# A change to a kernel

A Trainium2 kernel in raw Bass. Each change is traced through the code before it is run; then its result is given, and at the end why.

## The inputs

The reference program's inputs, by name, type and shape:

~~~text
x: float32 [64, 32, 512]
condB_codebook: float32 [64]
itok_Bx16_0_63: int32 [64, 16]
itok_B_207_1644: int32 [64]
L0_cond_weight: float32 [512, 512]
L0_cond_scale_log: float32 [512, 4, 1]
L0_cond_lora_A: float32 [64, 512]
L0_cond_lora_B: float32 [512, 64]
L1_cond_Wq: float32 [4096, 512]
L1_cond_Wk: float32 [1024, 512]
L1_cond_Wv: float32 [1024, 512]
L1_cond_Wo: float32 [512, 4096]
L1_cond_q_norm_w: float32 [128]
L1_cond_k_norm_w: float32 [128]
L1_cond_k_cache: float32 [64, 32, 8, 128]
L1_cond_v_cache: float32 [64, 32, 8, 128]
~~~

## The kernel

This version passes the check below. Parts that the changes do not touch are left out, as marked.

~~~python
import concourse.bass as bass
from concourse import mybir
from concourse.alu_op_type import AluOpType as ALU
from contextlib import ExitStack
ACT = mybir.ActivationFunctionType
AX = mybir.AxisListType
F32 = mybir.dt.float32
F16 = mybir.dt.float16
BF16 = mybir.dt.bfloat16
I32 = mybir.dt.int32
U32 = mybir.dt.uint32
P = 128
B, S, HID = 64, 32, 512
D, HQ, HK = 128, 32, 8
REP = HQ // HK
PAGES, PSIZE, NPP = 64, 32, 16
L = NPP * PSIZE
NKEY = L + S
TILES = B * S // P
BPT = P // S
HALVES = 2
KVH = HK // HALVES
QHH = KVH * REP
IC = HID // P
CH = L // P
# ... lines 26 to 30 left out
NORMED = [0, 1, 3, 4, 5]
QUERY_GROUPS = len(NORMED) - 1
PPC = P // PSIZE
PCOL = KVH * 2 * PSIZE
# ... lines 35 to 40 left out
NUM_CHUNK = 8
PASSES = [(c, a, b) for c in range(IC) for a, b in ((0, 0), (0, 1), (1, 0))]
NPASS = len(PASSES)
FIRST_PLAN = dict(
    proj={2 * k + 2 + i: (k, i) for k in range(GROUPS) for i in range(2)},
    squares={2 * k + 3: k for k in NORMED}, scale={2 * k + 4: k for k in NORMED},
    rope={2 * k + 4: k for k in NORMED}, add={2 * k + 5: k for k in NORMED},
    turn={2 * k + 5: k for k in NORMED}, turned={2 * k + 6: k for k in NORMED}, values=7)
TILE_PLAN = dict(
    proj={0: [(0, 0, 8)], 1: [(0, 8, 12), (1, 0, 4)], 2: [(1, 4, 12)], 3: [(2, 0, 8)], 4: [(2, 8, 12)],
          5: [(3, 0, 6)], 6: [(3, 6, 12)], 7: [(4, 0, 6)], 8: [(4, 6, 12)], 9: [(5, 0, 6)], 10: [(5, 6, 12)]},
    squares={1: 0, 3: 1, 6: 3, 8: 4, 10: 5}, values=5, values_low=6, keys_low=6,
    root={2: 0, 4: 1, 7: 3, 9: 4, 11: 5}, scale={2: 0, 4: 1, 7: 3, 9: 4, 11: 5},
    rope={3: 0, 5: 1, 8: 3, 10: 4, 12: 5}, add={4: 0, 6: 1, 9: 3, 11: 4, 13: 5},
# ... lines 55 to 62 left out
ALL_TILES = HALVES * TILES
ROUND = 1.5 * 2.0 ** 23
LORA_SCALE = 32.0 / 64.0
def build(nc, x, codebook, block_table, seqlens, weight, scale_log, lora_A, lora_B,
# ... lines 67 to 72 left out
    kT_d = nc.dram_tensor("keys_transposed", (HALVES * PAGES, D, PCOL), F16).ap()
    v_d = nc.dram_tensor("values_split", (PAGES * PSIZE * HALVES, 2 * KVH * D), F16).ap()
    xT_d = nc.dram_tensor("x1_transposed", (TILES, P, IC * 2 * P), F16).ap()
    rope_d = nc.dram_tensor("rope_table", (TILES, P, ROPE), F32).ap()
    page_d = nc.dram_tensor("page_numbers", (HALVES * B * NPP,), I32).ap()
    wd_d = nc.dram_tensor("weights_split", (GROUPS + KVH, P, 4, 2 * HID), F16).ap()
    page_row = page_d.rearrange("(o n) -> o n", o=1)
    vn_d = nc.dram_tensor("new_values", (2, 2, P, KVH * D), F16).ap()
    mask_d = nc.dram_tensor("mask_rows", (B, L), BF16).ap()
    ctx = ExitStack()
    with ctx:
# ... lines 84 to 95 left out
        pages = sb("pages", [P, 2 * NPP * PCOL + 2 * CH * PROW], F16)
        pages3 = sb("pages3", [P, NPP * PCOL], F16)
        kT = [m.rearrange("p (a h l n) -> p a h l n", a=NPP, h=KVH, l=2) for m in (pages[:, 0:NPP * PCOL], pages[:, NPP * PCOL:2 * NPP * PCOL], pages3[:, :])]
        vS = pages[:, 2 * NPP * PCOL:].rearrange("p (b c l n) -> p b c l n", b=2, c=CH, l=2)
# ... lines 100 to 118 left out
        NB4 = B * CH
        rows = sb("rows", [P, HALVES * NB4], U32)
        page_no = sb("page_no", [1, 2 * NUM_CHUNK * NPP], I32)
# ... lines 122 to 126 left out
        expo = small[:, 4:8]
        var = [small[:, 8:12], small[:, 12:16]]
        rstd = [small[:, 16:20], small[:, 20:24]]
        Sp = pb("Sp", [P, 2 * 512], F32)
        Op = pb("Op", [P, 512], F32)
        PTp = pb("PTp", [P, 512], F32)
        WOp = pb("WOp", [P, 512], F32)
        TRp = pb("TRp", [P, 512], F32)
        PR = pb("PR", [P, 2, 512], F32)
        block_sems = {n: sem(n) for n in (
            "loaded", "codebook_loaded", "tables_loaded", "positions", "angles", "abs_done", "trig_done", "table_part", "table_done", "bank_summed", "weff_turned", "weff_hi", "weff_lo", "const_done", "chain_v", "chain_g", "chain_a", "pe_done", "evac_hi", "evac_lo", "jump_turned", "x_first", "stage_first", "stage_loaded_0", "stage_loaded_1",
            "table_loaded", "wsrc_loaded_0", "wsrc_loaded_1", "w_turned", "w_hi", "w_lo", "w_stored", "w_moved", "wo_part",
            "wt_loaded_0", "wt_loaded_1", "wt_loaded_2", "wt_loaded_3", "wt_loaded_4", "wt_loaded_5", "wot_loaded_0", "wot_loaded_1", "wot_loaded_2", "wot_loaded_3", "x_loaded_0", "x_loaded_1", "x_loaded_2", "x_loaded_3", "xa_done", "xa_hi", "xa_lo", "mm_done", "x1_done", "xb_done", "xb_hi", "xb_lo", "table_stored",
            "k_loaded_0", "k_loaded_1", "k_loaded_2", "v_loaded_0", "v_loaded_1", "numbers_loaded",
# ... lines 141 to 147 stand in the diff
        G = type("G", (), block_sems)
        x_loaded = [G.x_loaded_0, G.x_loaded_1, G.x_loaded_2, G.x_loaded_3]
        stage_loaded = [G.stage_loaded_0, G.stage_loaded_1]
        wsrc_loaded = [G.wsrc_loaded_0, G.wsrc_loaded_1]
        wt_loaded = [G.wt_loaded_0, G.wt_loaded_1, G.wt_loaded_2, G.wt_loaded_3, G.wt_loaded_4, G.wt_loaded_5]
        wot_loaded = [G.wot_loaded_0, G.wot_loaded_1, G.wot_loaded_2, G.wot_loaded_3]
        rows_paired = [G.rows_paired_0, G.rows_paired_1]
        mask_loaded = [G.mask_loaded_0, G.mask_loaded_1]
        v5_loaded = [G.v5_loaded_0, G.v5_loaded_1]
        k_loaded, v_loaded = [G.k_loaded_0, G.k_loaded_1, G.k_loaded_2], [G.v_loaded_0, G.v_loaded_1]
        nums = sorted(s.num if hasattr(s, "num") else int(s) for s in sem_numbers)
        x1_stored = [sem("x1_stored_0"), sem("x1_stored_1")]
        xT_stored = [sem("xT_stored_0"), sem("xT_stored_1")]
        kept = sorted(s.num if hasattr(s, "num") else int(s) for s in x1_stored + xT_stored)
        assert kept == list(range(nums[-1] + 1, nums[-1] + 5))
        def clear(stores_too=True):
            nc.all_engine_barrier(sems_to_clear=range(nums[0], (kept if stores_too else nums)[-1] + 1))
        big = Wt[:, :].bitcast(F32)
        wgt = big[:, 0:2048]
        delta = big[:, 2048:4096]
        norm = big[:, 4096:6144]
        acc = big[:, 6144:8192]
        tmp = big[:, 8192:12288]
# ... lines 171 to 177 stand in the diff
        slog = scr[:, 1920:1936]
        ifreq = scr[:, 1936:2000]
        cbc = scr[0:63, 2000:2002]
        lBT = scr[0:64, 2048:2560]
        cb, thr, lo, hi, wne = (scr[:, 2560 + 64 * i:2624 + 64 * i] for i in range(5))
        seqf, wq_b, wk_b, stacked = scr[:, 2880:2944], scr[:, 7168:7296], scr[:, 8064:8192], scr[:, 3392:3584]
        tiny = scr[:, 2944:3008]
        es = [scr[:, 3008 + 16 * i:3024 + 16 * i] for i in range(6)]
        thr2, jump2, jump2_lo = (scr[:, 3264 + 32 * i:3296 + 32 * i] for i in range(3))
        jump2_hi = scr[:, 3360:3376].bitcast(F16)
        scale_t, rscale_t = scr[:, 3104:3120], scr[:, 3120:3136]
        eint = scr[:, 3136:3152].bitcast(I32)
        pos = scr[:, 3152:3168]
        piota = scr[:, 3168:3169]
        cmp64 = scr[:, 3200:3264]
        base = tiny[:, 0:1]
        iota_k = scr[:, 7296:7808]
        mask_tab = scr[0:B, 7808:8064].bitcast(BF16)
        seq_col = scr[0:B, 3169:3170].bitcast(I32)
        seq_colf = scr[0:B, 3170:3171]
# ... lines 198 to 200 left out
        ang = scr[:, 4096:5120]
        ak = scr[:, 5120:6144]
        ar = scr[:, 6144:7168]
# ... lines 204 to 214 left out
        pf = pages[:, :].bitcast(F32)
        kin = [pf[:, 0:1024], pf[:, 1024:2048], kTn[:, :, :, :].rearrange("p a b c -> p (a b c)").bitcast(F32)]
        vin = [pf[:, 2048:3072], pf[:, 3072:4096], v5[:, 0, :, :].rearrange("p b n -> p (b n)").bitcast(F32)]
        kst = [pages[:, c0:c0 + 1024].rearrange("p (q h l n) -> p q h l n", q=PPC, h=KVH, l=2) for c0 in (8192, 9216, 14336, 15360)]
        vst = [pages[:, 10240 + 2048 * r:10240 + 2048 * (r + 1)].rearrange("p (f l n) -> p f l n", f=HALVES, l=2) for r in range(2)]
        kin_loaded, vin_loaded = [G.kin_0, G.kin_1, G.kin_2], [G.vin_0, G.vin_1, G.vin_2]
        kst_stored, vst_stored = [G.kst_0, G.kst_1, G.kst_2, G.kst_3], [G.vst_0, G.vst_1]
        q_bank = [Sp[:, 0:512], Sp[:, 512:1024], PR[:, 0, :], PR[:, 1, :]]
        t_bank = [Op[:, :], PTp[:, :], WOp[:, :]]
        OTs = OT[:, :, :, :, :].rearrange("p a b c d -> p (a b c d)")
        weT = OTs[:, 0:4096].rearrange("p (c l n) -> p c l n", c=IC, l=2)
        wq_v = Wq.rearrange("(f g c p) i -> f g p c i", f=HALVES, g=KVH, p=P)
        wk_v = Wk.rearrange("(f c p) i -> f p c i", f=HALVES, p=P)
# ... lines 228 to 233 stand in the diff
            if GROUP_COL[s] == KCOL:
                return wk_v[half]
            return wv_v[half] if GROUP_COL[s] == VCOL else wq_v[half, GROUP_COL[s] // HID]
        def load_stage(sp, half, s):
            sp.dma_start(stage[s % 2], weight_source(half, s)).then_inc(stage_loaded[s % 2], 16)
        xin = OTs[:, 4096:8192].bitcast(F32).rearrange("p (r n) -> p r n", r=4)
        xTs = qT[:, 1, :, :].rearrange("p b c -> p (b c)")
        xTa = [xTs[:, 1024 * i:1024 * (i + 1)].rearrange("p (c l n) -> p c l n", c=IC, l=2) for i in range(2)]
        x1b = [masked[:, 0, 0:HID], masked[:, 1, 0:HID]]
        xTb = [pts[:, i, :, :].rearrange("p l n -> p (l n)").rearrange("p (c l n) -> p c l n", c=IC, l=2) for i in range(2)]
        TPS = TILES
        NC = PAGES // PPC
        NI = NC * HALVES
        with nc.Block() as block:
# ... lines 248 to 250 left out
            def _(sp):
# ... lines 252 to 266 left out
                for dst, src in ((seq_raw, seqlens.rearrange("(o n) -> o n", o=1).to_broadcast([P, B])),
# ... lines 268 to 270 left out
                    sp.dma_start(dst, src).then_inc(G.tables_loaded, 16)
                sp.dma_start(seq_col, seqlens.rearrange("(n o) -> n o", o=1)).then_inc(G.mask_table, 16)
                sp.dma_start(bt_raw, page_list.to_broadcast([P, B * NPP])).then_inc(G.pages_loaded, 16)
                load(1)
                load(2)
                for c in range(NC):
                    for f in range(HALVES):
                        n = HALVES * c + f
                        sp.wait_ge(G.kt_lo, n + 1)
                        sp.dma_start(kT_d[f * PAGES + PPC * c:f * PAGES + PPC * (c + 1), :, :].rearrange("q d x -> d q x"),
                                     kst[n % 4].rearrange("p q h l n -> p q (h l n)")).then_inc(kst_stored[n % 4], 16)
                    sp.wait_ge(G.v_lo, c + 1)
                    sp.wait_ge(G.v_lo_second, c + 1)
                    sp.dma_start(v_d[c * P * HALVES:(c + 1) * P * HALVES, :].rearrange("(p f) x -> p f x", f=HALVES),
# ... lines 285 to 293 stand in the diff
                    sp.wait_ge(done, 16 * NI // 4)
                for done in vst_stored:
                    sp.wait_ge(done, 16 * NC // 2)
                sp.wait_ge(G.mask_stored, 16)
                sp.wait_ge(G.table_stored, 64)
                for t in range(4):
                    sp.dma_start(xin[:, t, :], x_d[t]).then_inc(G.x_first, 16)
                sp.wait_ge(G.pages_stored, 32)
                sp.dma_start(stage[0], weight_source(0, 0)).then_inc(G.stage_first, 16)
                sp.wait_ge(G.x_first, 64)
                sp.wait_ge(G.stage_first, 16)
            @block.tensor
            def _(pe):
                def turn(n):
                    c, f = n // HALVES, n % HALVES
# ... lines 309 to 336 left out
                nc.tensor.matmul(TRp[:, 0:NCB], tiny[0:63, 8:9].to_broadcast([63, P]), ident[0:63, 0:NCB], start=True, stop=True).then_inc(G.jump_turned, 1)
# ... lines 338 to 344 left out
                for step in range(STEPS):
                    phase, j = divmod(step, NP)
# ... lines 347 to 375 left out
            def _(a):
# ... lines 377 to 384 left out
                def values_high(c):
# ... lines 386 to 388 left out
                    nc.scalar.activation(vst[c % 2][:, :, 0, :], vin[c % 3].rearrange("p (f n) -> p f n", f=HALVES), ACT.Copy).then_inc(G.v_hi, 1)
# ... lines 390 to 407 left out
                for i in range(2):
                    cols = slice(i * 2 * HID, (i + 1) * 2 * HID)
                    a.wait_ge(G.norm_done_first, i + 1)
                    nc.scalar.activation(pair_rows[0][0:64, cols], norm[0:64, cols], ACT.Copy).then_inc(G.rows_paired_0, 1)
# ... lines 412 to 416 left out
                for step in range(STEPS):
                    phase, j = divmod(step, NP)
                    if 8 <= step < 24 and step % 4 == 2:
                        half, i = divmod((step - 8) // 4, 2)
                        cols = slice(i * 2 * HID, (i + 1) * 2 * HID)
                        nc.scalar.activation(pair_rows[1][64 * half:64 * half + 64, cols], norm[64:128, cols], ACT.Copy).then_inc(G.rows_paired_1, 1)
# ... lines 423 to 432 left out
                    if step in (47, 50, 56, 59):
# ... lines 434 to 436 left out
                        ts_ = slice(h8 * TILES // 2, (h8 + 1) * TILES // 2)
# ... lines 438 to 453 left out
            def _(v):
                n = [0]
                def link(ins):
                    n[0] += 1
                    ins.then_inc(G.chain_v, 1)
                    v.wait_ge(G.chain_v, n[0])
# ... lines 460 to 463 left out
                def angles(step):
# ... lines 465 to 473 left out
                    if step == 1:
                        m = V.tensor_scalar(ak, ang, 0.15915494309189535, ROUND, ALU.mult, ALU.add)
                    if step == 2:
                        m = V.tensor_scalar(ak, ak, -ROUND, None, ALU.add)
                    if step == 3:
                        m = V.scalar_tensor_tensor(ar, ak, -c1, ang, ALU.mult, ALU.add)
                    if step == 4:
                        m = V.scalar_tensor_tensor(ar, ak, -c2, ar, ALU.mult, ALU.add)
                    if step == 5:
                        m = V.scalar_tensor_tensor(ar, ak, -c3, ar, ALU.mult, ALU.add)
# ... lines 484 to 489 left out
                def tables(step):
# ... lines 491 to 493 left out
                    part = e if not sine else 1 - e
                    wb = (wq_b, wk_b)[w][:, part * hd:(part + 1) * hd].rearrange("p (o n) -> p o n", o=1).to_broadcast([P, TILES, hd])
# ... lines 496 to 503 left out
                V.memset(halfpi, float(3.141592653589793 / 2))
# ... lines 505 to 508 left out
                link(V.tensor_reduce(out=tiny[:, 1:2], in_=cb_raw, op=ALU.max, axis=AX.X, apply_absolute_value=True))
                link(V.tensor_scalar(tiny[:, 2:3], tiny[:, 1:2], 1e-8, None, ALU.max))
                link(V.reciprocal(tiny[:, 3:4], tiny[:, 2:3]))
                link(V.tensor_scalar(cb, cb_raw, tiny[:, 3:4], None, ALU.mult))
                link(V.tensor_scalar(cbc, cbc, tiny[0:63, 3:4], None, ALU.mult))
                link(V.tensor_tensor(thr[:, 0:63], cb[:, 0:63], cb[:, 1:64], ALU.add))
                link(V.tensor_scalar(thr[:, 0:63], thr[:, 0:63], 0.5, None, ALU.mult))
                link(V.tensor_tensor(tiny[0:63, 4:5], cbc[:, 0:1], cbc[:, 1:2], ALU.add))
                link(V.tensor_scalar(tiny[0:63, 4:5], tiny[0:63, 4:5], 0.5, None, ALU.mult))
# ... lines 518 to 531 left out
                tc = tiny[0:63, 4:5]
                link(V.scalar_tensor_tensor(cmp64[0:63, :], lo[0:63, :], tc, wne[0:63, :], ALU.is_equal, ALU.mult, accum_out=tiny[0:63, 5:6]))
                link(V.scalar_tensor_tensor(cmp64[0:63, :], hi[0:63, :], tc, wne[0:63, :], ALU.is_equal, ALU.mult, accum_out=tiny[0:63, 6:7]))
                link(V.tensor_scalar(cmp64[0:63, 0:63], thr[0:63, 0:63], tc, None, ALU.is_equal))
                link(V.tensor_reduce(out=tiny[0:63, 7:8], in_=cmp64[0:63, 0:63], op=ALU.add, axis=AX.X))
                link(V.reciprocal(tiny[0:63, 9:10], tiny[0:63, 7:8]))
                link(V.tensor_tensor(tiny[0:63, 8:9], tiny[0:63, 5:6], tiny[0:63, 6:7], ALU.subtract))
                V.tensor_scalar(tiny[0:63, 8:9], tiny[0:63, 8:9], tiny[0:63, 9:10], None, ALU.mult).then_inc(G.sq_done, 1)
# ... lines 540 to 542 left out
                link(V.tensor_scalar(ek, slog, 1.4426950408889634, ROUND, ALU.mult, ALU.add))
                link(V.tensor_scalar(ek, ek, -ROUND, None, ALU.add))
                link(V.tensor_scalar(ek, ek, -126.0, 127.0, ALU.max, ALU.min))
                link(V.scalar_tensor_tensor(er, ek, -ln2h, slog, ALU.mult, ALU.add))
                link(V.scalar_tensor_tensor(er, ek, -ln2l, er, ALU.mult, ALU.add))
                link(V.tensor_scalar(ep, er, 1.0 / 5040, None, ALU.mult))
                for c in (1.0 / 720, 1.0 / 120, 1.0 / 24, 1.0 / 6, 0.5, 1.0):
                    link(V.scalar_tensor_tensor(ep, ep, c, er, ALU.add, ALU.mult))
                link(V.tensor_scalar(ep, ep, 1.0, None, ALU.add))
                link(V.tensor_scalar(eint, ek, 127.0, float(2 ** 23), ALU.add, ALU.mult))
# ... lines 553 to 557 left out
                for c in range(4):
                    cols = slice(c * HID, (c + 1) * HID)
                    v.wait_ge(G.delta_done, c + 1)
                    V.tensor_tensor(norm[:, cols], wgt[:, cols], delta[:, cols], ALU.add).then_inc(G.norm_sum, 1)
# ... lines 562 to 566 left out
                for c in range(4):
                    cols = slice(c * HID, (c + 1) * HID)
                    v.wait_ge(G.norm_sum, c + 1)
                    m = V.tensor_tensor(norm[:, cols].rearrange("p (g i) -> p g i", i=P), norm[:, cols].rearrange("p (g i) -> p g i", i=P),
# ... lines 571 to 573 left out
                for i in range(2):
                    cols = slice(i * 2 * HID, (i + 1) * 2 * HID)
                    v.wait_ge(G.norm_done_first, i + 1)
                    V.tensor_copy(pair_rows[0][64:128, cols], norm[0:64, cols]).then_inc(G.rows_paired_0, 1)
# ... lines 578 to 581 left out
                for step in range(STEPS):
                    phase, j = divmod(step, NP)
# ... lines 584 to 597 left out
                    if step == 56:
                        v.wait_ge(G.mask_table, 17)
                        V.tensor_scalar(mask_tab, iota_k[0:B, :], seq_colf, NEG, ALU.is_ge, ALU.mult).then_inc(G.mask_table, 1)
# ... lines 601 to 604 left out
                for k in range(4):
# ... lines 606 to 608 left out
                    V.scalar_tensor_tensor(a_, q_bank[k], base, norm[:, c0:c1], ALU.add, ALU.subtract).then_inc(G.weff_chain, 1)
                    v.wait_ge(G.weff_chain, 2 * k + 1)
                    V.tensor_tensor(a_, a_, norm[:, c0:c1], ALU.add).then_inc(G.weff_chain, 1)
                    v.wait_ge(G.weff_chain, 2 * k + 2)
                    for g_ in range(4 * k, 4 * k + 4):
                        group = slice(g_ * P, (g_ + 1) * P)
                        m = V.scalar_tensor_tensor(acc[:, group], acc[:, group], scale_t[:, g_:g_ + 1], delta[:, group], ALU.mult, ALU.add)
                    m.then_inc(G.weff_done, 1)
                    if k >= 1:
                        weff_low(k - 1)
                weff_low(3)
            @block.gpsimd
            def _(g):
                n = [0]
                def link(ins):
                    n[0] += 1
# ... lines 625 to 631 stand in the diff
                                    pattern=[[-1, P]], channel_multiplier=1).then_inc(G.const_done, 1)
                link(Q.memset(negident, 0.0))
                Q.affine_select(out=negident, in_=negident, compare_op=ALU.not_equal, fill=-1.0, base=0,
                                pattern=[[-1, P]], channel_multiplier=1).then_inc(G.const_done, 1)
                link(Q.memset(stacked[:, :], 0.0))
                for i, (c0, first) in enumerate(((0, 0), (0, -64), (P, 0), (P, -64))):
                    m = Q.affine_select(out=stacked[:, c0:c0 + 64], in_=stacked[:, c0:c0 + 64], compare_op=ALU.not_equal, fill=1.0, base=first,
                                        pattern=[[-1, 64]], channel_multiplier=1)
                    if i < 3:
                        link(m)
                    else:
                        m.then_inc(G.const_done, 1)
                link(Q.iota(iota_k[:, :], pattern=[[1, L]], base=0, channel_multiplier=0,
                            allow_small_or_imprecise_dtypes=True))
                for q in range(4):
                    link(Q.iota(piota[32 * q:32 * q + 32, :], pattern=[[0, 1]], base=0, channel_multiplier=1,
                                allow_small_or_imprecise_dtypes=True))
                link(Q.tensor_scalar(tiny[:, 10:11], piota, float(HALVES), 0.0, ALU.mult, ALU.add))
                link(Q.tensor_scalar(tiny[:, 11:12], piota, float(HALVES), 1.0, ALU.mult, ALU.add))
                g.wait_ge(G.tables_loaded, 4 * 16)
                link(Q.tensor_copy(seqf[:, 0:B], seq_raw))
                for q in range(4):
# ... lines 654 to 676 stand in the diff
                                         in_offset=bass.IndirectOffsetOnAxis(ap=rows[:, n * CH + c:n * CH + c + 1], axis=0)).then_inc(v_loaded[n % 2], 16)
        def page_numbers(place):
            return nc.values_load_multi_w_load_instructions(page_no[0:1, place * NPP:(place + 1) * NPP], engines=[mybir.EngineType.SP],
                                                            min_val=0, max_val=HALVES * PAGES - 1,
                                                            skip_runtime_bounds_check_because="the table is bounded to 0 .. PAGES - 1 on the chip before it is stored")[1]
        def load_numbers(sp, chunk):
            first = 2 + chunk * NUM_CHUNK
            n = min(NUM_CHUNK, HALVES * B - first)
            place = chunk % 2 * NUM_CHUNK
            sp.dma_start(page_no[0:1, place * NPP:(place + n) * NPP], page_row[:, first * NPP:(first + n) * NPP]).then_inc(G.numbers_loaded, 16)
        def load_pages(sp, numbers, buf, which=range(NPP)):
            for a_ in which:
                sp.dma_start(kT[buf][:, a_, :, :, :].rearrange("p h l n -> p (h l n)"),
                             kT_d[bass.ds(numbers[a_], 1), :, :].rearrange("o d x -> (o d) x")).then_inc(k_loaded[buf], 16)
        def pages_before(batch):
            return sum(m % KBUFS == batch % KBUFS for m in range(2, batch + 1))
        def load_mask(sp, batch):
            sp.dma_start(mask[:, batch % 2, S:], mask_d[batch % B:batch % B + 1, :].to_broadcast([P, L])).then_inc(mask_loaded[batch % 2], 16)
        def store_new_values(sp, tile):
            sp.dma_start(vn_d[tile % 2].rearrange("l p n -> p l n"), vn[:, :, :]).then_inc(G.vn_stored, 16)
        def load_new_values(sp, tile):
            for place, part in enumerate((0, 1, 0)):
                sp.dma_start(v5[place * S:(place + 1) * S, tile % 2, :, :], vn_d[tile % 2, part].rearrange("(b p) n -> p b n", b=BPT)).then_inc(v5_loaded[tile % 2], 16)
# ... lines 700 to 715 left out
        def piece_dest(p, part):
            return WoT[:, p, part, :] if p < OWN else wdst[:, part, :]
# ... lines 718 to 721 left out
        def weight_dest(k, part):
            s, j = k // 4, k % 4
            return Wp[:, :, part, GROUP_COL[s] + j * P:GROUP_COL[s] + (j + 1) * P]
        def first_block():
# ... lines 726 to 732 left out
            def norm_no(k):
                return NORMED.index(k)
            turn_bank = Sp[:, 512:1024]
            def rotated(k, part):
                if k == 0:
                    return turn_bank.rearrange("p (h n) -> p h n", h=4), kTn[:, 0, part, :].rearrange("p (h n) -> p h n", h=4)
                h = NORMED.index(k) - 1
                dst = qT[:, 0, part, h * HID:(h + 1) * HID].rearrange("p (b r n) -> p b r n", b=BPT, r=REP)
# ... lines 741 to 743 left out
            with nc.Block() as block:
                @block.sync
                def _(sp):
                    sp.dma_start(page_no[0:1, 0:2 * NPP], page_row[:, 0:2 * NPP]).then_inc(G.numbers_loaded, 16)
# ... lines 748 to 752 left out
                    numbers = page_numbers(0)
                    load_pages(sp, numbers, 0)
                    for t in range(4, TPS + 5):
                        if t < TPS + 4:
                            sp.wait_ge(G.x1_done, t - 3)
                        if t < TPS:
                            sp.dma_start(xin[:, t % 4, :], x_d[t]).then_inc(x_loaded[t % 4], 16)
                        if t < TPS + 4:
                            sp.dma_start(out_d[t - 4], x1b[t % 2]).then_inc(x1_stored[t % 2], 16)
                        if t >= 5:
                            sp.wait_ge(G.xb_lo, t - 4)
                            sp.dma_start(xT_d[t - 5], x_turned(t - 5).rearrange("p c l n -> p (c l n)")).then_inc(xT_stored[(t - 5) % 2], 16)
                        if t in (5, 7, 9, 11):
# ... lines 766 to 771 stand in the diff
                        if t == 14:
                            sp.wait_ge(G.vn_stored, 16)
                            load_new_values(sp, 0)
# ... lines 775 to 780 stand in the diff
                        if t == 18:
                            sp.wait_ge(G.proj_done, GROUPS)
                            sp.wait_ge(xT_stored[1], 16)
                            sp.wait_ge(xT_stored[0], 16)
                            load_xT(sp, 1)
                    sp.wait_ge(G.numbers_loaded, 32)
                    for buf in range(2):
                        sp.wait_ge(k_loaded[buf], 16 * NPP)
                        sp.wait_ge(mask_loaded[buf], 16)
                    sp.wait_ge(v5_loaded[0], 3 * 16)
                    sp.wait_ge(G.xT_loaded, 16)
                @block.tensor
                def _(pe):
                    def turn_x(t):
# ... lines 795 to 827 left out
                    def project(k, m0, m1):
                        if m0 == 0:
                            if k == 0:
                                pe.wait_ge(G.xb_lo, 1)
                            if k - 2 in NORMED:
                                pe.wait_ge(G.scaled, norm_no(k - 2) + 1)
                            elif k == 4:
# ... lines 835 to 841 left out
                    def turn_rotated(k):
                        m_ = norm_no(k)
                        pe.wait_ge(G.rope_done, m_ + 1)
# ... lines 845 to 850 left out
                    for t in range(STEPS):
                        first, second = pieces_of(t)
                        if t + 1 < TPS:
                            turn_x(t + 1)
                        if first is not None:
                            turn_weights(first)
                        if t in plan["proj"]:
                            k, part = plan["proj"][t]
                            project(k, 6 * part, 6 * part + 3)
# ... lines 860 to 867 left out
                        if t in plan["proj"]:
                            project(k, 6 * part + 3, 6 * part + 6)
# ... lines 870 to 872 left out
                def _(a):
# ... lines 874 to 886 left out
                    def squares(k):
                        m_ = norm_no(k)
# ... lines 889 to 891 left out
                        if m_ >= 2:
                            a.wait_ge(G.rstd_done, 2 * (m_ - 1))
# ... lines 894 to 897 left out
                    def scale_heads(k):
                        m_ = norm_no(k)
                        a.wait_ge(G.rstd_done, 2 * (m_ + 1))
# ... lines 901 to 907 left out
                    def rotated_high(k):
                        a.wait_ge(G.tr_done, norm_no(k) + 1)
                        src, dst = rotated(k, 0)
                        nc.scalar.activation(dst, src, ACT.Copy).then_inc(G.tr_hi, 1)
                    hi_x(0)
                    for t in range(STEPS):
# ... lines 914 to 924 left out
                        if t in plan["squares"]:
                            squares(plan["squares"][t])
# ... lines 927 to 929 left out
                def _(v):
# ... lines 931 to 937 left out
                    def add_x(t):
# ... lines 939 to 942 left out
                        V.scalar_tensor_tensor(x1b[t % 2], PR[:, t % 2, :], 1.0 / WS, xin[:, t % 4, :], ALU.mult, ALU.add).then_inc(G.x1_done, 1)
# ... lines 944 to 947 left out
                    def rotate(k):
                        m_ = norm_no(k)
# ... lines 950 to 954 left out
                        if m_ >= 1:
                            v.wait_ge(G.rope_done, m_)
# ... lines 957 to 965 left out
                    def rotated_low(k):
                        v.wait_ge(G.tr_hi, norm_no(k) + 1)
                        src, dst = rotated(k, 1)
                        _, high = rotated(k, 0)
                        V.tensor_tensor(dst, src, high, ALU.subtract).then_inc(G.tr_lo, 1)
# ... lines 971 to 991 left out
                def _(g):
                    def root(k):
                        m_ = norm_no(k)
                        g.wait_ge(G.var_done, m_ + 1)
                        nc.gpsimd.tensor_scalar(rstd[m_ % 2], var[m_ % 2], 1.0 / D, EPS * WS * WS, ALU.mult, ALU.add).then_inc(G.rstd_done, 1)
                        g.wait_ge(G.rstd_done, 2 * m_ + 1)
                        nc.gpsimd.tensor_tensor(rstd[m_ % 2], rstd[m_ % 2], expo, ALU.pow).then_inc(G.rstd_done, 1)
                    def add_rotated(k):
                        m_ = norm_no(k)
                        g.wait_ge(G.rope_part, m_ + 1)
                        nc.gpsimd.tensor_tensor(qr[:, m_ % 2, :], qr[:, m_ % 2, :], rs_[:, :], ALU.add).then_inc(G.rope_done, 1)
                    nc.gpsimd.memset(v5[:, :, :, :], 0.0).then_inc(G.v5_zero, 1)
                    g.wait_ge(G.v5_zero, 1)
                    for n in range(2):
                        for c in range(CH):
                            gather(n, c)
                    for t in range(STEPS):
                        if t in plan["add"]:
# ... lines 1010 to 1015 stand in the diff
            clear(stores_too=False)
        def tile_block(tts, proj, wo):
            NT = len(tts)
            NU = UPT * NT
            NB = BPT * NT
            FLUSH = 4
            plan = TILE_PLAN
            slots = [(s, tts[s // UPT], s % UPT) for s in range(UPT * NT)]
            NWO = len(plan["wo"])
            piece_at = {g: p for p, g in enumerate(PIECE_SLOTS)}
            def unit(u):
                tt = tts[u // UPT]
                return tt, (u % UPT) // KVH, u % KVH, (u // KVH) % 2
            def bank(k):
                return PR[:, k % 2, :]
            def norm_no(ti, k):
                return ti * len(NORMED) + NORMED.index(k)
            def turn_no(ti, k):
                return ti * QUERY_GROUPS + NORMED.index(k) - 1
            with nc.Block() as block:
                def rotated(tt, k, part):
                    nt = 1 - tt
                    h = NORMED.index(k) - 1
                    dst = qT[:, nt, part, h * HID:(h + 1) * HID].rearrange("p (b r n) -> p b r n", b=BPT, r=REP)
                    return TRp[:, :].rearrange("p (r b n) -> p b r n", r=REP, b=BPT), dst
                @block.sync
                def _(sp):
# ... lines 1043 to 1057 left out
                    for batch in range(2, NB + 1):
                        past = batch - KBUFS
                        ti, b = divmod(past, BPT)
                        if batch < NB:
                            chunk, place = divmod(batch - 2, NUM_CHUNK)
# ... lines 1063 to 1082 left out
                        if batch < NB:
                            for part in (range(0, 5), range(5, 10), range(10, NPP)):
                                load_pages(sp, numbers, batch % KBUFS, part)
# ... lines 1086 to 1097 left out
                        if b == 2 and ti + 1 < NT:
                            if ti >= 1:
                                sp.wait_ge(G.pv_done, UPT * ti)
                            sp.wait_ge(G.vn_stored, 16 * (ti + 1))
# ... lines 1102 to 1117 left out
                    for buf in range(KBUFS):
                        sp.wait_ge(k_loaded[buf], 16 * NPP * sum(n % KBUFS == buf for n in range(2, NB)))
# ... lines 1120 to 1124 left out
                def _(pe):
                    c5_out = Op[:, P:2 * P]
                    def scores(u):
                        tt, b, h, par = unit(u)
                        n = u // KVH
                        if u % KVH == 0 and n >= 2:
                            pe.wait_ge(k_loaded[n % KBUFS], 16 * NPP * pages_before(n))
# ... lines 1132 to 1137 left out
                        for k, (ql, kl) in enumerate(((0, 0), (0, 1), (1, 0))):
                            nc.tensor.matmul(Sp[:, 512:1024].rearrange("p (a n) -> p a n", a=NPP), qT[:, tt, ql, q0:q0 + P], kT[n % KBUFS][:, :, h, kl, :],
# ... lines 1140 to 1143 left out
                    def turn_probs(u):
# ... lines 1145 to 1147 left out
                        for c in range(CH):
                            m = nc.tensor.transpose(PTp[:, c * P:(c + 1) * P], masked[:, u % 3, S + c * P:S + (c + 1) * P], ident[:, :])
                        m.then_inc(G.pt_done, 1)
                    def turn_new(u):
                        pe.wait_ge(G.n5_done, u + 1)
                        nc.tensor.matmul(c5_out, n5[:, u % 2, :], ident16[:, :], start=True, stop=True).then_inc(G.c5_done, 1)
                    def values(u):
# ... lines 1155 to 1158 left out
                        if u % KVH == 0 and n >= 2:
                            pe.wait_ge(v_loaded[par], 16 * CH * (n // 2))
# ... lines 1161 to 1165 left out
                        pe.wait_ge(G.p5_done, u + 1)
                        k = 0
                        for part, low in ((0, 0), (0, 1), (1, 0)):
                            for c in range(CH):
                                nc.tensor.matmul(o, vS[:, par, c, low, h * D:(h + 1) * D], pts[:, u % 2, part, c * P:(c + 1) * P], start=(k == 0), stop=False)
                                k += 1
                        nc.tensor.matmul(o, v5[:, tt, b, h * D:(h + 1) * D], p5[:, u % 2, :], start=False, stop=True).then_inc(G.pv_done, 1)
                    def project(ti, tt, k, m0, m1):
                        if m0 == 0:
                            if k >= 2 or ti - 1 in proj:
                                before = ti * GROUPS + k - 2
                                tj, kj = divmod(before, GROUPS)
                                if kj == 2:
                                    pe.wait_ge(G.vn_lo, tj + 1)
                                else:
                                    pe.wait_ge(G.scaled, norm_no(tj, kj) + 1)
# ... lines 1182 to 1190 left out
                    def turn_rotated(ti, k, sl):
                        m_ = norm_no(ti, k)
                        pe.wait_ge(G.rope_done, m_ + 1)
# ... lines 1194 to 1205 left out
                    def output(ti, tt, first, last, ready=0):
                        n = wo.index(ti)
                        if first == 0 and n >= 1:
                            pe.wait_ge(G.y_done, n)
                        if ready or first == 0:
                            pe.wait_ge(G.o_lo, ready or UPT * ti)
                        if first == 0 and ti == 1:
                            pe.wait_ge(G.w_lo, OWN)
                        for hq in range(first, last):
# ... lines 1215 to 1253 left out
                def _(a):
                    c5_out = Op[:, P:2 * P]
                    def new_probs(u):
                        a.wait_ge(G.c5_done, u + 1)
                        if u >= 2:
                            a.wait_ge(G.pv_done, u - 1)
                        nc.scalar.activation(p5[:, u % 2, :], c5_out, ACT.Copy).then_inc(G.p5_done, 1)
# ... lines 1261 to 1272 left out
                    def o_high(u):
                        tt, b, h, par = unit(u)
                        a.wait_ge(G.pv_done, u + 1)
                        if u + 1 < NU:
                            a.wait_ge(G.c5_done, u + 2)
# ... lines 1278 to 1281 left out
                    def squares(ti, k):
                        m_ = norm_no(ti, k)
# ... lines 1284 to 1286 left out
                        if m_ >= 2:
                            a.wait_ge(G.rstd_done, 2 * (m_ - 1))
# ... lines 1289 to 1292 left out
                    def scale_heads(ti, k):
                        m_ = norm_no(ti, k)
                        a.wait_ge(G.rstd_done, 2 * (m_ + 1))
# ... lines 1296 to 1301 left out
                    def new_values(ti, tt):
                        a.wait_ge(G.proj_done, ti * GROUPS + 3)
                        if ti >= 1:
                            a.wait_ge(G.vn_stored, 16 * ti)
                        nc.scalar.activation(vn[:, 0, :], bank(2), ACT.Copy, scale=1.0 / WS).then_inc(G.vn_hi, 1)
                    def rotated_high(ti, tt, k):
                        if k == 0:
                            a.wait_ge(G.rope_done, norm_no(ti, k) + 1)
                            if ti >= 1:
                                a.wait_ge(G.keys_turned, 16 * ti)
                            nc.scalar.activation(split[:, 0, :], qr[:, norm_no(ti, k) % 2, :], ACT.Copy).then_inc(G.split_high, 1)
                            return
                        a.wait_ge(G.tr_done, turn_no(ti, k) + 1)
                        src, dst = rotated(tt, k, 0)
                        nc.scalar.activation(dst, src, ACT.Copy).then_inc(G.tr_hi, 1)
# ... lines 1317 to 1326 left out
                    for s, tt, sl in slots:
# ... lines 1328 to 1339 left out
                        if ti in proj:
                            if sl in plan["scale"]:
                                scale_heads(ti, plan["scale"][sl])
                            if sl in plan["squares"]:
                                squares(ti, plan["squares"][sl])
# ... lines 1345 to 1353 left out
                def _(v):
                    V = nc.vector
                    def maxima(u):
# ... lines 1357 to 1365 left out
                        if u >= 3:
                            v.wait_ge(G.pt_done, u - 2)
                            v.wait_ge(G.n5_done, u - 2)
                        V.tensor_tensor_reduce(out=masked[:, u % 3, :], in0=Sp[:, 512 - S:1024], in1=mask[:, par, :], scale=-SCALE, scalar=BIG,
                                               op0=ALU.add, op1=ALU.min, accum_out=nmax[u % 2]).then_inc(G.max_done, 1)
# ... lines 1371 to 1378 left out
                    def o_low(u):
                        tt, b, h, par = unit(u)
                        v.wait_ge(G.o_hi, u + 1)
                        if u + 1 < NU:
                            v.wait_ge(G.p5_done, u + 2)
# ... lines 1384 to 1386 left out
                    def rotate(ti, tt, k):
                        m_ = norm_no(ti, k)
# ... lines 1389 to 1391 left out
                        before, kb = divmod(m_ - 2, len(NORMED))
# ... lines 1393 to 1396 left out
                        if m_ >= 1:
                            v.wait_ge(G.rope_done, m_)
# ... lines 1399 to 1407 left out
                    def rotated_low(ti, tt, k):
                        v.wait_ge(G.tr_hi, turn_no(ti, k) + 1)
                        src, dst = rotated(tt, k, 1)
                        _, high = rotated(tt, k, 0)
                        V.tensor_tensor(dst, src, high, ALU.subtract).then_inc(G.tr_lo, 1)
# ... lines 1413 to 1415 left out
                    def residual(ti):
# ... lines 1417 to 1419 left out
                        V.scalar_tensor_tensor(y[:, :], WOp[:, :], 1.0 / WS, y[:, :], ALU.mult, ALU.add).then_inc(G.y_done, 1)
# ... lines 1421 to 1453 left out
                def _(g):
                    def root(ti, k):
                        m_ = norm_no(ti, k)
                        g.wait_ge(G.var_done, m_ + 1)
                        nc.gpsimd.tensor_scalar(rstd[m_ % 2], var[m_ % 2], 1.0 / D, EPS * WS * WS, ALU.mult, ALU.add).then_inc(G.rstd_done, 1)
                        g.wait_ge(G.rstd_done, 2 * m_ + 1)
                        nc.gpsimd.tensor_tensor(rstd[m_ % 2], rstd[m_ % 2], expo, ALU.pow).then_inc(G.rstd_done, 1)
                    def add_rotated(ti, k):
                        m_ = norm_no(ti, k)
                        g.wait_ge(G.rope_part, m_ + 1)
                        nc.gpsimd.tensor_tensor(qr[:, m_ % 2, :], qr[:, m_ % 2, :], rs_[:, :], ALU.add).then_inc(G.rope_done, 1)
                    def keys_low(ti):
                        g.wait_ge(G.split_high, ti + 1)
                        nc.gpsimd.tensor_tensor(split[:, 1, :], qr[:, norm_no(ti, 0) % 2, :], split[:, 0, :], ALU.subtract).then_inc(G.split_low, 1)
                    def new_columns(u):
                        g.wait_ge(G.norm_done, u + 1)
                        if u >= 2:
                            g.wait_ge(G.c5_done, u - 1)
                        new = masked[:, u % 3, 0:S]
                        nc.gpsimd.tensor_copy(n5[:, u % 2, 0:2 * S].rearrange("p (a n) -> p a n", a=2),
                                              new.rearrange("p (o n) -> p o n", o=1).to_broadcast([P, 2, S])).then_inc(G.n5_high, 1)
                        g.wait_ge(G.n5_high, u + 1)
                        nc.gpsimd.tensor_tensor(n5[:, u % 2, 2 * S:3 * S], new, n5[:, u % 2, 0:S], ALU.subtract).then_inc(G.n5_done, 1)
                    for s, tt, sl in slots:
# ... lines 1478 to 1482 left out
                        if ti in proj and sl in plan["add"]:
                            add_rotated(ti, plan["add"][sl])
                        if ti in proj and sl == plan["keys_low"]:
                            keys_low(ti)
                        m, place = divmod(s - 3, KVH)
# ... lines 1488 to 1493 left out
                    for par in range(2):
                        g.wait_ge(v_loaded[par], 16 * CH * sum(n % 2 == par for n in range(2, NB)))
                        g.dma_reset(range(v_loaded[par].num, v_loaded[par].num + 1))
# ... lines 1497 to 1502 left out
def kernel(**inputs):
# ... lines 1504 to 1515 left out
    out = nc.dram_tensor("out_y", (B, S, HID), F32, kind="ExternalOutput").ap()
# ... lines 1517 to 1519 left out
~~~

## The check

Each version is built for the chip and then run in the instruction-level simulator with its race detector on. The run must end, and the outputs must be finite and agree with the reference within bounds. A version can fail by a data race, a semaphore race, a deadlock, NaN or inf, wrong values, a read of memory that it has not written, or a refusal by the build. The simulator fills memory that was never written with NaN and refuses most reads of bytes that still belong to an earlier tile.

## Change 1, to the kernel above

~~~diff
--- before.py
+++ after.py
@@ -141,7 +141,7 @@
             "mask_loaded_0", "mask_loaded_1", "mask_table", "mask_stored", "mask16_done", "diag_done", "summed", "kin_0", "kin_1", "kin_2", "vin_0", "vin_1", "vin_2", "kt_turned", "kt_hi", "kt_lo", "v_hi", "v_lo",
             "kst_0", "kst_1", "kst_2", "kst_3", "kt_rest", "v_rest", "v_lo_second", "lora_loaded", "weight_loaded", "pages_loaded", "lora_turned", "lora_copied", "deltas", "delta_done", "norm_sum", "norm_done_first", "steps_ready", "rows_paired_0", "rows_paired_1", "pair_sums", "sums_out", "bank_joined", "vst_0", "vst_1", "weff_done", "weff_chain",
             "qk_done", "max_done", "exp_done", "rinv_done", "norm_done",
-            "n5_high", "n5_done", "c5_done", "p5_done", "v5_loaded_0", "v5_loaded_1", "pages_bounded", "pages_stored", "vn_stored", "v5_zero",
+            "n5_high", "n5_done", "c5_done", "p5_done", "v5_loaded_0", "v5_loaded_1", "pages_bounded", "page_steps", "pages_stored", "vn_stored", "v5_zero",
             "pt_done", "pt_hi", "pt_lo", "pv_done", "o_hi", "o_lo",
             "proj_done", "sq_done", "var_done", "rstd_done", "scaled", "rope_part", "rope_done",
             "tr_done", "tr_hi", "tr_lo", "split_high", "split_low", "keys_turned", "vn_hi", "vn_lo", "y_done", "yin_loaded", "y_stored", "xT_loaded")}
@@ -171,7 +171,8 @@
         scr = WoT[:, :, :, :].rearrange("p a b c -> p (a b c)").bitcast(F32)
         bt_raw = scr[:, 0:1024].bitcast(I32)
         seq_raw = scr[:, 1024:1088].bitcast(I32)
-        bt_next = pages3[:, 0:2 * B * NPP].bitcast(I32)
+        bt_next = [pages3[:, 0:B * NPP].bitcast(I32), scr[:, 7296:7808].bitcast(I32)]
+        bt_float = scr[:, 3584:4096]
         lB = scr[:, 1088:1344].rearrange("p (c r) -> p c r", c=4)
         lA = scr[0:64, 1344:1856]
         cb_raw = scr[:, 1856:1920]
@@ -228,6 +229,32 @@
         wv_v = Wv.rearrange("(f c p) i -> f p c i", f=HALVES, p=P)
         wo_v = Wo.rearrange("(c p) (f g n) -> f g p c n", p=P, f=HALVES, g=KVH)
         stage = [m.bitcast(F32).rearrange("p (c n) -> p c n", c=4) for m in (pages3[:, :], pages[:, NPP * PCOL:2 * NPP * PCOL])]
+        PAGE_STEPS = 13
+        def page_table(g, part, step):
+            cols = slice(512 * part, 512 * part + 512)
+            if step == 0:
+                m = nc.gpsimd.tensor_copy(bt_float, bt_raw[:, cols])
+            elif step == 1:
+                m = nc.gpsimd.tensor_scalar(bt_float, bt_float, float(PAGES - 1), 0.0, ALU.min, ALU.max)
+            elif step == 2:
+                m = nc.gpsimd.tensor_copy(bt_raw[:, cols], bt_float)
+            elif step < 11:
+                q, f = divmod(step - 3, HALVES)
+                pr = slice(32 * q, 32 * q + 32)
+                first = f * B * CH + 128 * part
+                m = nc.gpsimd.tensor_scalar(rows[pr, first:first + 128], bt_float[pr, :].rearrange("p (n q) -> p n q", q=4)[:, :, q],
+                                            float(PSIZE * HALVES), tiny[pr, 10 + f:11 + f], ALU.mult, ALU.add)
+            elif step == 11:
+                m = nc.gpsimd.tensor_scalar(bt_float, bt_float, 1.0, float(PAGES), ALU.mult, ALU.add)
+            else:
+                nc.gpsimd.tensor_copy(bt_next[part], bt_float).then_inc(G.pages_bounded, 1)
+                g.wait_ge(G.pages_bounded, 1)
+                return
+            m.then_inc(G.page_steps, 1)
+            g.wait_ge(G.page_steps, step + 1)
+        def store_page_numbers(sp, part):
+            sp.dma_start(page_row[:, 512 * part:512 * part + 512], bt_raw[0:1, 512 * part:512 * part + 512]).then_inc(G.pages_stored, 16)
+            sp.dma_start(page_row[:, B * NPP + 512 * part:B * NPP + 512 * part + 512], bt_next[part][0:1, :]).then_inc(G.pages_stored, 16)
         def weight_source(half, s):
             if s >= GROUPS:
                 return wo_v[half, s - GROUPS]
@@ -285,9 +312,8 @@
                                  vst[c % 2].rearrange("p f l n -> p f (l n)")).then_inc(vst_stored[c % 2], 16)
                     if c + 3 < NC:
                         load(c + 3)
-                sp.wait_ge(G.pages_bounded, 2)
-                sp.dma_start(page_row[:, 0:B * NPP], bt_raw[0:1, :]).then_inc(G.pages_stored, 16)
-                sp.dma_start(page_row[:, B * NPP:], bt_next[0:1, :]).then_inc(G.pages_stored, 16)
+                sp.wait_ge(G.pages_bounded, 1)
+                store_page_numbers(sp, 0)
                 sp.wait_ge(G.mask_table, 18)
                 sp.dma_start(mask_d, mask_tab).then_inc(G.mask_stored, 16)
                 for done in kst_stored:
@@ -625,7 +651,6 @@
                     ins.then_inc(G.chain_g, 1)
                     g.wait_ge(G.chain_g, n[0])
                 Q = nc.gpsimd
-                btf = scr[:, 3584:4096]
                 for m in (ident, ident16):
                     link(Q.memset(m[:, :], 0.0))
                     Q.affine_select(out=m[:, :], in_=m[:, :], compare_op=ALU.not_equal, fill=1.0, base=0,
@@ -654,23 +679,9 @@
                     pr = slice(32 * q, 32 * q + 32)
                     Q.tensor_scalar(pos[pr, :], seqf[pr, 0:B].rearrange("p (t q) -> p t q", q=4)[:, :, q], piota[pr, :], None, ALU.add).then_inc(G.positions, 1)
                     g.wait_ge(G.positions, q + 1)
-                def page_table(part):
-                    cols = slice(512 * part, 512 * part + 512)
-                    link(Q.tensor_copy(btf, bt_raw[:, cols]))
-                    link(Q.tensor_scalar(btf, btf, float(PAGES - 1), 0.0, ALU.min, ALU.max))
-                    link(Q.tensor_copy(bt_raw[:, cols], btf))
-                    for q in range(4):
-                        pr = slice(32 * q, 32 * q + 32)
-                        src = btf[pr, :].rearrange("p (n q) -> p n q", q=4)[:, :, q]
-                        for f in range(HALVES):
-                            first = f * NB4 + 128 * part
-                            link(Q.tensor_scalar(rows[pr, first:first + 128], src, float(PSIZE * HALVES), tiny[pr, 10 + f:11 + f], ALU.mult, ALU.add))
-                    link(Q.tensor_scalar(btf, btf, 1.0, float(PAGES), ALU.mult, ALU.add))
-                    Q.tensor_copy(bt_next[:, cols], btf).then_inc(G.pages_bounded, 1)
-                    g.wait_ge(G.pages_bounded, part + 1)
                 g.wait_ge(G.pages_loaded, 16)
-                for part in range(2):
-                    page_table(part)
+                for step in range(PAGE_STEPS):
+                    page_table(g, 0, step)
         clear()
         def gather(n, c):
             nc.gpsimd.indirect_dma_start(out=vS[:, n % 2, c, :, :].rearrange("p l n -> p (l n)"), out_offset=None, in_=v_d,
@@ -766,6 +777,9 @@
                             s = (t - 1) // 2
                             sp.wait_ge(G.pe_done, 4 * (s - 1))
                             load_stage(sp, 0, s)
+                        if t == 16:
+                            sp.wait_ge(G.pages_bounded, 1)
+                            store_page_numbers(sp, 1)
                         if t == 13:
                             sp.wait_ge(G.vn_lo, 1)
                             store_new_values(sp, 0)
@@ -775,6 +789,8 @@
                         if t == 15:
                             sp.wait_ge(G.pe_done, WPIECES)
                             numbers = page_numbers(1)
+                        if t == 17:
+                            sp.wait_ge(G.pages_stored, 32)
                             load_numbers(sp, 0)
                         if 15 <= t < 19:
                             load_pages(sp, numbers, 1, range(4 * (t - 15), 4 * (t - 15) + 4))
@@ -1010,6 +1026,9 @@
                             add_rotated(plan["add"][t])
                         if t in plan["squares"]:
                             root(plan["squares"][t])
+                        for step in range(2 * (t - 4), min(2 * (t - 4) + 2, PAGE_STEPS)):
+                            if step >= 0:
+                                page_table(g, 1, step)
                     for par in range(2):
                         g.wait_ge(v_loaded[par], 16 * CH)
                         g.dma_reset(range(v_loaded[par].num, v_loaded[par].num + 1))
~~~

### Trace

1. The diff, hunk by hunk.
- `page_steps` joins `block_sems`.
- `bt_next` becomes two int32 views of 512 columns: `pages3[:, 0:B*NPP]` and `scr[:, 7296:7808]`. `bt_float` names `scr[:, 3584:4096]`.
- New helpers: `page_table(g, part, step)` with 13 steps, and `store_page_numbers`.
- Setup SP waits `pages_bounded` 1 and stores part 0 only.
- Setup Pool drops `btf` and its own `page_table`, and runs 13 steps of part 0.
- First block SP stores part 1 at t == 16. `load_numbers(sp, 0)` moves from t == 15 to t == 17, behind `pages_stored` 32.
- First block Pool runs part 1, two steps per trip from t = 4.

2. Step arithmetic. For step 3 to 10, `q, f = divmod(step - 3, 2)` gives (0,0) ... (3,1): eight `rows` writes, as in the removed nested loops. Step 11 forms `x + 64`; step 12 converts. Part 0 writes `rows` columns 0..127 and 256..383; part 1 writes 128..255 and 384..511. `rows` is 2*256 = 512 wide. All 512 are covered, once each.

3. Pool ordering inside a part. The Trainium skill's GPSIMD page says consecutive Pool instructions are no barrier between cores, so each dependency wants a semaphore wait. Steps 0..11 each do `.then_inc(G.page_steps, 1)` and wait for `step + 1`. Step 12 increments `pages_bounded` and waits 1. In setup `page_steps` goes 1..12. Would a stale 12 satisfy the waits in the first block? `clear()` stands between, and its range starts at `nums[0]` and covers `block_sems`, which now includes `page_steps`. Values restart at 0, and so does `pages_bounded`.

4. Trips in the first block. `range(2*(t-4), min(2*(t-4)+2, 13))` with `step >= 0`: t = 0..3 give only negatives; t = 4 gives 0, 1; t = 7 gives 6, 7; t = 10 gives 12 alone; t = 11 gives range(14, 13), empty. `FIRST_PLAN` reaches `turned` at 2*5+6 = 16, so the loop must extend past 10. All 13 steps run in order.

5. Is every input of part 1 still there after the barrier? It reads `bt_raw[:, 512:1024]` and `tiny[:, 10:12]`. `bt_raw` is `scr[:, 0:1024]`; the printed views start at 1024 or above, and the old code read `bt_raw[0:1, :]` near the end of setup, so partition 0 at least had to survive. The other partitions feed `rows`; no printed line writes them after the load. `tiny` columns 10 and 11 are written once from `piota`, under `link`; printed later writes stay in columns 1 to 9, and column 0 is `base`. Lines 198-200 and 204-214 are left out and could name another view; nothing printed shows one.

6. Does the first block write `WoT`, which underlies `scr`? `piece_dest` targets `WoT` for `p < OWN`. The first block's stage loads come at t in (5, 7, 9, 11), giving s = 2, 3, 4, 5; with 0 and 1 that is the six projection groups, which `weight_dest` sends to `Wp`. `wait_ge(G.pe_done, WPIECES)` closes that set before buffer 1 is reused. The tile block waits `w_lo` for `OWN` after a clear, so the own pieces are written there. By the printed lines `scr` stays untouched in the first block.

7. Destination `scr[:, 7296:7808]` is `iota_k`. Its printed reader is the DVE `mask_tab` instruction at setup step 56, before `clear()`. `mask_tab` starts at 7808, so it is adjacent and not overlapping. Part 0's `bt_next` is in `pages3`, and its writes to `scr` (`bt_raw`, `bt_float`) end below column 7296, so `iota_k` is intact during setup. Size: 7808 - 7296 = 512 int32, matching `bt_float`.

8. Part 0 destination: 1024 F16 columns of `pages3` are 512 int32. It aliases `stage[0]`, but `sp.wait_ge(G.pages_stored, 32)` precedes `sp.dma_start(stage[0], ...)`. Two stores at 16 each make 32. Part 1 avoids `pages3`, which in the first block receives stage loads.

9. Do the early readers need part 1? Initial `page_no` takes `page_row[0:32]`, stored by setup. `load_numbers(sp, 0)` takes 32..159, also part 0. First-block gathers use `rows` columns n*4+c = 0..7, part 0, disjoint from the Pool writes to 128..255 and 384..511. Part 1 DRAM ranges are 512..1023 and 1536..2047, disjoint from both reads. Tile-block gathers and later chunks come after `clear(stores_too=False)`, which is an all-engine barrier.

10. SP order. `for t in range(4, 21)` reaches 16, 17 and 20. At t = 16 SP waits `pages_bounded` 1, issues two stores, and at t = 17 waits 32, from a cleared zero. The full count means the data landed, as the DMA page of the Trainium skill states, so the DMA reads of `bt_raw` and `bt_next[1]` also end inside this block. `numbers = page_numbers(1)` remains at t = 15 and reads columns 16..31 of `page_no` before SP issues the load that overwrites columns 0..127 at t = 17. The closing `numbers_loaded` 32 counts the initial load plus this one.

11. Can SP at t = 16 and Pool block each other? Pool finishes part 1 at trip 10, behind `root` for squares at 2k+3 (up to 9) and `add_rotated` at 2k+5 (5 and 7 by then). Those need x tiles and stages that SP issued by about t = 11, with stage 5 at t = 11 itself. SP at t = 16 has already passed `x1_done` 13, so computation is beyond trip 10. Pool's page steps wait only on Pool. No cycle.

12. Other waits on removed counts: `pages_bounded` 2 was awaited by SP, now 1; no other printed wait names it. `btf` has no reader left in the Pool body, and `chain_g` loses links together with its own running count `n[0]`. One more semaphore shifts the numbers; `kept == nums[-1] + 1 ..` follows because the four kept ones are still allocated after the dictionary. The printed names come to roughly 150, under the 256 the skill gives per core; the count reserved elsewhere is not stated.

13. Operand legality: the same Pool copies and `tensor_scalar` forms as before, all in SBUF. The scalar `tiny[pr, 10+f:11+f]` and the outputs start on the same 32-partition slices. DMA shapes are [1, 512] int32 on both sides.

14. Weighing. No fault was found. The riskiest new access is Pool's part 1 read and write of `scr` after setup, since `scr` is `WoT`; it closes on the first block staging only s = 0..5 for `Wp`, with the barrier before the tile blocks. The residue is the hidden views of step 5 and the semaphore total. The forecast is a pass.

Verdict before the run: it passes the check (chance of passing: 85 in 100).

### Result

The version failed with a data race.

~~~text
RaceCondition: Serialization hazard (Pool instruction with Q7 core 2 reading SBUF partitions 32-47 then Pool instruction with Q7 core 0 reading SBUF partitions 32-47): the earlier instruction completes at semaphore $160 >= 64 and engine Pool has only waited for $160 >= 0 when the current instruction issues; two Q7 cores both reading, or both writing, the same 16 SBUF partitions at the same time can corrupt data and hang the Pool engine (seen on trn2 hardware). Make the Pool engine wait for the earlier instruction's completion before it issues the current one.
Earlier instruction:
I-3295 :  PL DMACopy out=[dt.float16@pages_set+11264:[[16384, 128], [1, 1024]]] in=[dt.float16@values_split_set:[[1024, 4096], [1, 1024]], dt.uint32@rows_set+3:[[512, 128], [1, 1]], R[Pool_last_index_3293]] queue=qPoolDynamic mode=Copy oob_is_err=True cce_op=AluOpType.bypass single_packet=False ant_dge_precooked=False  update:S[v_loaded_0]+=16
Current instruction:
I-3328 :  PL TensorScalarPtr wait:S[page_steps]>=5 out=[dt.uint32@rows_set+16512:[[512, 32], [1, 128]]] in=[dt.float32@WoT_set+265729:[[8192, 32], [4, 128]], 64, dt.float32@WoT_set+265098:[[8192, 32], [1, 1]]] op0=AluOpType.mult reverse0=False op1=AluOpType.add reverse1=False apply_transpose=False is_tensor_scalar_addr=False is_scalar_tensor_tensor=False is_tensor_tensor_scan=False negate_second_output=False  update:S[page_steps]++1
~~~

## Trying a fix

The earlier instruction is a gather of batch 0: it reads `rows` column 3 on 128 partitions and increments `v_loaded_0`. Four such gathers make 64; Pool has waited for 0. The current one, waiting `page_steps` 5, is step 5: `divmod(2, 2)` gives q = 1, so operands start at partition 32. Q7 cores are counted from that start, hence core 0 reads 32-47, which core 2 reads in the gather. Disjoint columns do not help. The added first-block call `page_table(g, 1, step)` runs the quarter slices while both batches' gathers may be in flight. Pool must first wait for `16 * CH` on both semaphores. Steps 0 to 4 start at partition 0, so trip 6, which runs steps 4 and 5, suffices. Setup part 0 precedes every gather.

~~~diff
--- before.py
+++ after.py
@@ -1027,4 +1027,7 @@
                         if t in plan["squares"]:
                             root(plan["squares"][t])
+                        if t == 6:
+                            for par in range(2):
+                                g.wait_ge(v_loaded[par], 16 * CH)
                         for step in range(2 * (t - 4), min(2 * (t - 4) + 2, PAGE_STEPS)):
                             if step >= 0:
~~~

Before step 5, Pool has waited for 64 on `v_loaded_0` and on `v_loaded_1`, so all eight gathers are complete and steps 5 to 10 meet none of them. The counts are those of the closing loop, and no later gather is issued in this block. The gathers wait on nothing that Pool produces later, so no cycle forms. What remains is a hidden writer of `scr` in a left-out line, or a fault that the first stop hid; both seem unlikely. Chance of passing: 85 in 100.

The patched version failed with a data race.

~~~text
RaceCondition: Serialization hazard (Pool instruction with Q7 core 2 reading SBUF partitions 32-47 then Pool instruction with Q7 core 0 reading SBUF partitions 32-47): the earlier instruction is Pool instruction #62 and engine Pool is only synchronized with Pool instructions through #61 when the current instruction issues; two Q7 cores both reading, or both writing, the same 16 SBUF partitions at the same time can corrupt data and hang the Pool engine (seen on trn2 hardware). Make the Pool engine wait for the earlier instruction's completion before it issues the current one.
Earlier instruction:
I-3333 :  PL TensorTensor wait:S[rope_part]>=2 out=[dt.float32@qr_set+512:[[1024, 128], [1, 512]]] in=[dt.float32@qr_set+512:[[1024, 128], [1, 512]], dt.float32@rs__set:[[512, 128], [1, 512]]] op=AluOpType.add  update:S[rope_done]++1
Current instruction:
[cut]
~~~

### A second try, on top of the first

The first fault is gone: this message no longer names a gather, and another pair that it hid now shows. The earlier instruction waits `rope_part` 2 and increments `rope_done`: that is `add_rotated(1)`, on 128 partitions, issued by Pool at t = 7. The current one is cut. Trip 7 next runs steps 6 and 7, and step 6 has q = 1, whose core 0 reads 32-47, so it is likely step 6. It issues behind a wait on `page_steps` 6, which step 5 raised before the add, so the add may still run. Trip 9 has the same slip: the `pow` in `root(3)` precedes step 10, at partition 96. This repair waits for each helper's last increment, `norm_no(k) + 1` and `2 * norm_no(k) + 2`. Later trips wait on a newer page step.

~~~diff
--- before.py
+++ after.py
@@ -1025,6 +1025,8 @@
                         if t in plan["add"]:
                             add_rotated(plan["add"][t])
+                            g.wait_ge(G.rope_done, norm_no(plan["add"][t]) + 1)
                         if t in plan["squares"]:
                             root(plan["squares"][t])
+                            g.wait_ge(G.rstd_done, 2 * norm_no(plan["squares"][t]) + 2)
                         if t == 6:
                             for par in range(2):
~~~

After each add or root Pool now waits for its own last increment, so every quarter slice meets a finished predecessor, at trips 7 and 9 too. The counts agree with the printed readers: `rope_done` reaches `m_ + 1` and `rstd_done` reaches `2 * (m_ + 1)`. Pool waits only on what it has already issued, so no cycle is added. The remaining risk is an access to `scr` in a left-out line of the first block, which both stops would have hidden. Chance of passing: 87 in 100.

The patched version passed the check.

The pass confirms that the waits for the gathers, `add_rotated` and `root` together leave no pair that the check reports; it was not run on a chip. They cure the fault by real completion and keep the part 1 steps in the first block. Pool gives up running on past the gathers at trip 6. The waits after the helpers also act on trips where no quarter slice follows, so they order more than trips 7 and 9 need. The `rstd_done` wait was not tested alone.

## Why change 1 failed

The rule comes from the messages: two Q7 cores may not both read, or both write, the same 16 partitions at once. The cores are counted from the operand's start partition, so a quarter slice starting at 32, 64 or 96 uses another core map than an instruction on all 128 partitions. Different bytes do not excuse it.

In the passing kernel these slices ran in setup, linked, with the all-engine barrier of `clear()` before any gather or first-block helper.

The second fault has the same rule. Its current instruction is cut from the message, so that it was step 6 is inferred from the order of trip 7. A wait inside `page_table` covers the page steps before it, not a helper issued since.

A chip would be exposed too: the message says the hazard was seen on trn2 and can corrupt data or hang Pool.

The trace in hindsight. Step 9 stopped short. Its columns and ranges hold, but it set the gathers' `rows` columns 0..7 against the writes to 128..255 and 384..511 and closed on disjoint bytes, as if overlap in bytes were the only hazard between two Pool instructions. Step 3 quoted the warning about cores but applied it only inside `page_table`, through `page_steps`. It never looked at the Pool instructions outstanding around the inserted steps: the gathers, `add_rotated` and `root`. Step 13 accepted the sliced operands as legal because the forms were unchanged, though their neighbours were new.

The printed code showed it: `gather(n, c)` for both n before the loop, `g.wait_ge(v_loaded[par], 16 * CH)` only after it, and the slices in between. Step 4 had the trip arithmetic needed to place step 5 at t = 6, and step 11 listed `root` and `add_rotated` by trip, but only to look for a deadlock. Step 14 is false: it found no fault, forecast a pass and ranked the `scr` reuse as the riskiest access.

To carry over. When Pool instructions with different start partitions come to stand among one another, look for 16 partitions that two different cores would both read, or both write. Before Pool issues the later one, a wait or an explicit drain must cover the earlier instruction's completion, here for the gathers a wait to their full count, even where the bytes are disjoint.
